# A change to a kernel

A Trainium2 kernel in Tile for eight cores. Each change is traced through the code before it is run; then its result is given, and at the end why.

## The inputs

From the reference program:

~~~python
kernel_name = 'mk_conv_preact_d2_conv_nchw8_71512b'
_drawn_inputs = setup_float32
def setup_float32(seed: int = 0):
    np.random.seed(seed)
    _w = jnp.asarray
    def _rec_inputs():
        import jax
        import jax.numpy as jnp
        _gk = jax.random.key(0)
        x = -9.629e-05 + 1 * jax.random.normal(jax.random.fold_in(_gk, 1), (8, 8, 1024, 1024), jnp.float32)
        return x
    x = _rec_inputs()
    def _L0_conv_setup():
        import jax, jax.numpy as jnp
        import numpy as np
        import math
        B, C_IN, C_OUT = (32, 8, 8)
        H, W = (1024, 1024)
        KH, KW = (3, 3)
        STRIDE = 1
        PAD = 1
        key = jax.random.key(0)
        k1, k2, k3 = jax.random.split(key, 3)
        stdv = math.sqrt(1.0 / (C_IN * KH * KW))
        x = jax.random.normal(k1, (B, C_IN, H, W), dtype=jnp.float32)
        weight = jax.random.uniform(k2, (C_OUT, C_IN, KH, KW), dtype=jnp.float32, minval=-stdv, maxval=stdv)
        bias = jax.random.uniform(k3, (C_OUT,), dtype=jnp.float32, minval=-stdv, maxval=stdv)
        return {'input': x, 'weight': weight, 'bias': bias}
    _L0_conv_all = _L0_conv_setup()
    _L0_conv_in = {k: v for k, v in _L0_conv_all.items() if k in ('weight', 'bias', )}
    del _L0_conv_all
    def _L1_conv_setup():
        import jax, jax.numpy as jnp
        import numpy as np
        key = jax.random.key(0)
        k1, k2, k3 = jax.random.split(key, 3)
        x = jax.random.normal(k1, (16, 8, 1024, 1024), dtype=jnp.float32)
        weight = jax.random.normal(k2, (8, 8, 3, 3), dtype=jnp.float32) * 0.1
        bias = jax.random.normal(k3, (8,), dtype=jnp.float32) * 0.1
        return {'x': x, 'weight': weight, 'bias': bias}
    _L1_conv_all = _L1_conv_setup()
    _L1_conv_in = {k: v for k, v in _L1_conv_all.items() if k in ('weight', 'bias', )}
    del _L1_conv_all
    return {
        "x": x,
        "L0_conv_weight": _L0_conv_in["weight"],
        "L0_conv_bias": _L0_conv_in["bias"],
        "L1_conv_weight": _L1_conv_in["weight"],
        "L1_conv_bias": _L1_conv_in["bias"],
    }
def setup_float32(seed=0):
    import zlib
    import numpy as np
    out = dict(_drawn_inputs(seed))
    spreads = {}
    factors = {}
    for name, (base, spread) in spreads.items():
        noise = np.random.default_rng([zlib.crc32(name.encode()), seed]).standard_normal(out[name].shape)
        drawn = base * np.exp(spread * noise) if base else spread * noise
        out[name] = jnp.asarray(drawn.astype(out[name].dtype))
    for name, factor in factors.items():
        out[name] = (out[name] * factor).astype(out[name].dtype)
    return out
def setup_inputs():
    return {k: jnp.asarray(v).astype(jnp.bfloat16) for k, v in setup_float32(0).items()}
~~~

## The kernel

This version passes the check below.

~~~python
import numpy as np
import concourse.bass as bass
from concourse import mybir
from concourse.expressions import smax, smin
from concourse.libnrt import PhysicalAddress, get_dma_mask_from_physical, logical_to_physical_core_id
BF = mybir.dt.bfloat16
F32 = mybir.dt.float32
A = mybir.ActivationFunctionType
ALU = mybir.AluOpType
ET = mybir.EngineType
AX = mybir.AxisListType
NIMG = 8
C = 1024
CP = 1026
RING = 6
NORM = float(2 * 1024 * 1024)
PHYS = [[logical_to_physical_core_id(lg, nid, trn_type="TRN2") for lg in range(128)] for nid in range(2)]
GROUPS = [list(range(8))]
class Geo:
    def __init__(self, rows, nb, col):
        self.rows, self.nb, self.col = rows, nb, col
        self.off = 136 if rows == 146 else 116
        self.own = 8 if rows == 146 else 4
        self.order = list(range(1, nb - 1)) + [0, nb - 1]
        ng = rows // 16
        self.groups = []
        for g in [*range(1, ng), 0]:
            self.groups.append((16 * g, 16, self.pieces(16 * g, 16)))
        if rows % 16:
            self.groups.append((16 * ng, 4, self.pieces(16 * ng, 4)))
        else:
            self.groups.append(self.groups.pop(ng - 2))
        pos = {b: k for k, b in enumerate(self.order)}
        self.ready = [max(pos[b] for b, *_ in ps) for _, _, ps in self.groups]
    def pieces(self, r0, n):
        out, r = [], r0
        while r < r0 + n:
            last = r >= 12 * (self.nb - 1)
            b = self.nb - 1 if last else r // 12
            j = r - self.off if last else r % 12
            k = min(12 - j, r0 + n - r)
            out.append((b, j, k, r - r0))
            r += k
        return out
G8 = Geo(128, 11, 24)
G7 = Geo(146, 13, 0)
ACTPOS = (1, 3, 6, 8)
def geo(i):
    return G8 if i < 2 else G7
def input_shard_spec():
    return {}
def _tables():
    p = np.arange(128)
    row, ch = p // 8, p % 8
    grp = ch // 2
    onehot = (grp[:, None] == np.arange(4)[None, :]).astype(np.float32)
    core = np.zeros((8, 128, 56), np.float32)
    def own(idx, lo, up):
        j = row - idx
        return ((j >= lo) & (j < up)).astype(np.float32)[:, None] * onehot
    for pid in range(8):
        for g, w, last in ((G7, pid - 1, 6), (G8, pid, 7)):
            o = g.col
            m = np.ones((128, 4), np.float32)
            if w == 0:
                m[row < 2, 0] = 0
                m[row < 1, 2] = 0
            if w == last:
                m[row >= 14, 1] = 0
                m[row == 13, 3] = 0
            core[pid, :, o:o + 4] = m
            core[pid, :, o + 4:o + 8] = 1 - m
            if w < 0:
                continue
            hi = 12 if g is G8 or w == last else 10
            core[pid, :, o + 8:o + 12] = own(2, 0, 12) * ((g.nb - 1) * 1024 / NORM)
            core[pid, :, o + 12:o + 16] = own(2, g.own, hi) * (1024 / NORM)
            core[pid, :, o + 16:o + 20] = own(1, 0, 12) / NORM
            core[pid, :, o + 20:o + 24] = own(1, g.own, hi) / NORM
        core[pid, :, 48:52] = own(2, 0, 12) / NORM
        core[pid, :, 52:56] = own(2, 0, 12) * ((G8.nb - 1 - len(ACTPOS)) * 1024 / NORM)
    mask = np.zeros((128, 3, 14), np.float32)
    ident = np.zeros((128, 3, 112), np.float32)
    for kh in range(3):
        for o in range(14):
            mask[row - o == kh, kh, o] = 1
    for o in range(14):
        for c in range(8):
            ident[(row == o + 1) & (ch == c), 1, o * 8 + c] = 1
    shared = np.concatenate([mask.reshape(128, -1), ident.reshape(128, -1)], 1)
    sel = np.zeros((4, 128), np.float32)
    sel[grp, p] = 1
    rep = np.zeros((8, 128), np.float32)
    rep[ch, p] = 1
    return core, shared, sel, rep
def kernel(tc, ins, outs):
    nc = tc.nc
    x, out = ins["x"], outs[0]
    core_np, shared_np, sel_np, rep_np = _tables()
    bf = np.dtype(mybir.dt.np(BF))
    d_core = nc.inline_tensor(core_np, name="d_core")
    d_shared = nc.inline_tensor(shared_np.astype(bf), name="d_shared")
    d_sel = nc.inline_tensor(sel_np, name="d_sel")
    d_rep = nc.inline_tensor(rep_np.astype(bf), name="d_rep")
    pid = nc.sync.partition_id()
    base7 = nc.sync.snap(smax(pid - 1, 0) * 146)
    base8 = nc.sync.snap(pid * 128)
    from contextlib import ExitStack
    with ExitStack() as es:
        pool = es.enter_context(tc.sbuf_pool(name="big", bufs=1))
        small = es.enter_context(tc.sbuf_pool(name="small", bufs=2))
        psum = es.enter_context(tc.psum_pool(name="psum", bufs=3))
        psmall = es.enter_context(tc.psum_pool(name="psmall", bufs=2))
        es.enter_context(tc.manual_schedule(engines={ET.Pool, ET.SP, ET.PE, ET.Activation, ET.DVE}))
        X = [pool.tile([128, 13, CP], BF, name=f"x{q}") for q in range(2)]
        Y = [pool.tile([112, 13, CP], BF, name=f"y{q}") for q in range(2)]
        L = [pool.tile([128, 7, CP], BF, name=f"land{q}") for q in range(RING)]
        core = pool.tile([128, 56], F32, name="core")
        shared = pool.tile([128, 42 + 336], BF, name="shared")
        sel = pool.tile([4, 128], F32, name="sel")
        rep = pool.tile([8, 128], BF, name="rep")
        wc = [pool.tile([8, 73], BF, name=f"wc{q}") for q in range(2)]
        T = [pool.tile([128, 3, 112], BF, name="T0"), pool.tile([128, 3, 96], BF, name="T1")]
        rs_ = [pool.tile([128, 73], F32, name=f"rs{q}") for q in range(2)]
        eps = pool.tile([128, 1], F32, name="eps")
        junk = pool.tile([128, C], BF, name="junk")
        junk2 = pool.tile([128, C], BF, name="junk2")
        zero = pool.tile([128, 512], BF, name="zero")
        recv = [pool.tile([4, 8, 2], F32, name=f"recv{q}") for q in range(2)]
        dummy = pool.tile([128, 1], F32, name="dummy")
        nc.vector.memset(eps[:], 1e-5)
        nc.vector.memset(zero[:], 0.0)
        for q in range(2):
            nc.gpsimd.memset(X[q][:, G8.nb:13, :], 0.0)
        nc.scalar.dma_start(out=shared[:], in_=d_shared[:])
        nc.scalar.dma_start(out=rep[:], in_=d_rep[:])
        for q, nm in enumerate(("L0", "L1")):
            with nc.allow_non_contiguous_dma(reason="tiny weights"):
                nc.scalar.dma_start(out=wc[q][:, 0:72].rearrange("i (k o) -> i k o", o=8), in_=ins[f"{nm}_conv_weight"][:].rearrange("o i kh kw -> i (kh kw) o"))
                nc.scalar.dma_start(out=wc[q][:, 72:73], in_=ins[f"{nm}_conv_bias"][:].unsqueeze(1))
        nc.scalar.dma_start(out=core[:], in_=d_core[bass.ds(nc.scalar.partition_id(), 1)].rearrange("a p f -> (a p) f"))
        nc.scalar.dma_start(out=sel[:], in_=d_sel[:])
        nc.scalar.activation(dummy[:], eps[:], A.Sqrt)
        def load(i):
            g = geo(i)
            base = base8 if g is G8 else base7
            xt = X[i % 2]
            xv = x[i].rearrange("c r w -> r c w")
            def go():
                for b in g.order:
                    if b == 0:
                        nc.sync.dma_start(out=xt[16:128, 0, 1:1025], in_=xv[bass.ds(base, 14)])
                        nc.sync.dma_start(out=xt[0:16, 0, 1:1025], in_=xv[bass.ds(smax(base - 2, 0), 2)])
                    elif b == g.nb - 1:
                        nc.sync.dma_start(out=xt[0:112, b, 1:1025], in_=xv[bass.ds(base + (g.off - 2), 14)])
                        nc.sync.dma_start(out=xt[112:128, b, 1:1025], in_=xv[bass.ds(smin(base + (g.off + 12), 1022), 2)])
                    else:
                        nc.sync.dma_start(out=xt[:, b, 1:1025], in_=xv[bass.ds(base + (12 * b - 2), 16)])
            if i < 2:
                go()
            else:
                with tc.If(pid > 0):
                    go()
        load(0)
        load(1)
        masks = shared[:, 0:42].rearrange("p (k o) -> p k o", k=3)
        ident = shared[:, 42:378].rearrange("p (k m) -> p k m", k=3)
        def warm(n):
            ps = psum.tile([128, C], F32, name="ps", tag="conv")
            for _ in range(n):
                nc.tensor.matmul(ps[:, 0:512], lhsT=zero[:, 0:128], rhs=zero[:], start=True, stop=True)
        def spread(q):
            r = psmall.tile([128, 128], F32, name="r", tag="ps")
            nc.tensor.matmul(r[:, 0:73], lhsT=rep[:], rhs=wc[q][:], start=True, stop=True)
            nc.scalar.activation(rs_[q][:], r[:, 0:73], A.Identity)
        def build(q):
            no = 14 if q == 0 else 12
            t = T[q][:].rearrange("p k (o c) -> p k o c", c=8)
            tmp = small.tile([128, 3, no * 8], BF, name="tmp", tag="tmp", bufs=1)
            tv = tmp[:].rearrange("p k (o c) -> p k o c", c=8)
            for kh in range(3):
                mb = masks[:, kh, 0:no].unsqueeze(2).to_broadcast([128, no, 8])
                for kw in range(3):
                    rb = rs_[q][:, kh * 24 + kw * 8:kh * 24 + kw * 8 + 8].unsqueeze(1).to_broadcast([128, no, 8])
                    nc.gpsimd.tensor_tensor((t if kh == 0 else tv)[:, kw], mb, rb, ALU.mult)
                if kh:
                    nc.gpsimd.tensor_tensor(T[q][:], T[q][:], tmp[:], ALU.add)
        def bn_new():
            return small.tile([128, 13, 2, 6], F32, name="bn", tag="bn", bufs=2)
        def bn_block(i, bn, b):
            for h in range(2):
                nc.vector.bn_stats(bn[:, b, h, :], X[i % 2][:, b, 1 + 512 * h:513 + 512 * h])
        def bn_end(i, bn):
            nb = geo(i).nb
            ag = small.tile([128, 2, 2], F32, name="ag", tag="ag")
            nc.vector.bn_aggr(ag[:, 0, :], bn[:, 0:nb - 1].rearrange("p a b s -> p (a b s)"))
            nc.vector.bn_aggr(ag[:, 1, :], bn[:, nb - 1].rearrange("p b s -> p (b s)"))
            sq = small.tile([128, 2], F32, name="sq", tag="sq")
            nc.vector.tensor_tensor(sq[:], ag[:, :, 0], ag[:, :, 0], ALU.mult)
            nc.vector.tensor_tensor(ag[:, :, 1], ag[:, :, 1], sq[:], ALU.add)
            o = geo(i).col
            return [(ag[:, 0, :], o + 8), (ag[:, 1, :], o + 12)]
        nx = [0]
        def exchange(parts):
            pr = psmall.tile([128, 128], F32, name="pr", tag="ps")
            mine = small.tile([4, 2], F32, name="mine", tag="mine")
            k = parts[0][0].shape[0]
            for j, (ap, o) in enumerate(parts):
                nc.tensor.matmul(pr[0:4, 0:2], lhsT=core[0:k, o:o + 4], rhs=ap, start=j == 0, stop=j == len(parts) - 1)
            nc.vector.tensor_copy(mine[:], pr[0:4, 0:2])
            return send_stats(mine)
        def exchange_y(i, acc):
            g = geo(i)
            nb = g.nb
            pr = psmall.tile([128, 128], F32, name="pr", tag="ps")
            mine = small.tile([4, 2], F32, name="mine", tag="mine")
            prv = pr[0:4, 0:2 * nb].rearrange("p (b s) -> p b s", s=2)
            nc.tensor.matmul(prv[:, 0:nb - 1], lhsT=core[0:112, g.col + 16:g.col + 20], rhs=acc[:, 0:nb - 1, :], start=True, stop=True)
            nc.tensor.matmul(prv[:, nb - 1], lhsT=core[0:112, g.col + 20:g.col + 24], rhs=acc[:, nb - 1, :], start=True, stop=True)
            nc.vector.tensor_reduce(out=mine[:], in_=prv.rearrange("p b s -> p s b"), axis=AX.X, op=ALU.add)
            return send_stats(mine)
        def send_stats(mine):
            rv = recv[nx[0] % 2]
            nx[0] += 1
            with tc.collective(replica_groups=GROUPS, shared_outs=[rv[:]], sems=1, stream="st") as cc:
                inc = cc.remote_dma_broadcast_einops(rv[:], mine[:], remote_sem=cc.sems[0], repeat="R p f -> S p R f")
                cc.wait_inc(cc.sems[0], inc, acquire=[rv[:]])
            return rv
        def prep(i, rv, q):
            g = geo(i)
            kk, mm = (128, 112) if q == 0 else (112, 96)
            pb = psmall.tile([128, 128], F32, name="pb", tag="ps")
            nc.tensor.matmul(pb[:, 0:16], lhsT=sel[:], rhs=rv[:].rearrange("p r s -> p (r s)"), start=True, stop=True)
            dst = (X if q == 0 else Y)[i % 2]
            st = small.tile([128, 8], F32, name="st", tag="st", bufs=4)
            nc.vector.tensor_reduce(out=st[:, 0:2], in_=pb[:, 0:16].rearrange("p (r s) -> p s r", s=2), axis=AX.X, op=ALU.add)
            nc.vector.scalar_tensor_tensor(out=st[:, 2:3], in0=st[:, 0:1], scalar=st[:, 0:1], in1=st[:, 1:2], op0=ALU.mult, op1=ALU.subtract)
            nc.vector.tensor_scalar(st[:, 2:3], st[:, 2:3], -1.0, 0.0, ALU.mult, ALU.max)
            nc.scalar.activation(st[:, 3:4], st[:, 2:3], A.Sqrt, bias=eps[:])
            hl = small.tile([128, 2], BF, name="hl", tag="hl", bufs=4)
            nc.vector.tensor_copy(hl[:, 0:1], st[:, 0:1])
            nc.vector.tensor_copy(dst[0:kk, 0:g.nb, 0:CP:CP - 1], hl[0:kk, 0:1].unsqueeze(2).to_broadcast([kk, g.nb, 2]))
            nc.vector.tensor_tensor(hl[:, 1:2], st[:, 0:1], hl[:, 0:1], ALU.subtract)
            nc.vector.reciprocal(st[:, 4:5], st[:, 3:4])
            w = small.tile([128, 3, 112], BF, name="w", tag="w", bufs=4)
            for kw in range(3):
                nc.vector.scalar_tensor_tensor(out=w[0:kk, kw, 0:mm], in0=T[q][0:kk, kw], scalar=st[0:kk, 4:5], in1=ident[0:kk, kw, 0:mm], op0=ALU.mult, op1=ALU.add)
            nc.vector.tensor_tensor(st[:, 5:6], rs_[q][:, 72:73], st[:, 0:1], ALU.add)
            nc.vector.tensor_scalar(st[:, 6:8], core[:, g.col + 4 + 2 * q:g.col + 6 + 2 * q], hl[:, 0:1], None, ALU.mult)
            return dict(i=i, q=q, w=w, st=st, hl=hl, pb=pb, c=None)
        def prep_tail(P):
            i, q, w, st, hl, pb = P["i"], P["q"], P["w"], P["st"], P["hl"], P["pb"]
            g = geo(i)
            kk, mm = (128, 112) if q == 0 else (112, 96)
            dst = (X if q == 0 else Y)[i % 2]
            for j in range(6):
                kw, s = j // 2, j % 2
                nc.tensor.matmul(pb[0:mm, 32:33], lhsT=w[0:kk, kw, 0:mm], rhs=hl[0:kk, s:s + 1], start=j == 0, stop=j == 5)
            c = small.tile([112, 1], F32, name="c", tag="c", bufs=4)
            nc.vector.tensor_tensor(c[0:mm], st[0:mm, 5:6], pb[0:mm, 32:33], ALU.subtract)
            lo, up = (0, 16) if q == 0 else (0, 8)
            l = g.nb - 1
            m = g.col + 2 * q
            nc.vector.tensor_scalar(dst[lo:up, 0, :], dst[lo:up, 0, :], core[lo:up, m:m + 1], st[lo:up, 6:7], ALU.mult, ALU.add)
            nc.vector.tensor_scalar(dst[96:kk, l, :], dst[96:kk, l, :], core[96:kk, m + 1:m + 2], st[96:kk, 7:8], ALU.mult, ALU.add)
            P["c"] = c
        def conv(P, b):
            i, q, w = P["i"], P["q"], P["w"]
            src = (X if q == 0 else Y)[i % 2]
            kk, mm = (128, 112) if q == 0 else (112, 96)
            ps = psum.tile([128, C], F32, name="ps", tag="conv")
            for kw in range(3):
                for h in range(2):
                    nc.tensor.matmul(ps[0:mm, h * 512:h * 512 + 512], lhsT=w[0:kk, kw, 0:mm], rhs=src[0:kk, b, h * 512 + kw:h * 512 + kw + 512], start=kw == 0, stop=kw == 2)
            if P["c"] is None:
                prep_tail(P)
            return ps
        def c0blk(P, acc, b):
            ps = conv(P, b)
            yb = Y[P["i"] % 2][:, b, 1:1025]
            nc.scalar.activation(yb, ps[0:112], A.Identity, bias=P["c"][:], accum_out=acc[:, b, 0:1])
            nc.vector.scalar_tensor_tensor(out=junk[0:112], in0=yb, scalar=1.0, in1=yb, op0=ALU.mult, op1=ALU.mult, accum_out=acc[:, b, 1:2])
        def c1blk(P, b):
            ps = conv(P, b)
            nc.scalar.activation(Y[P["i"] % 2][0:96, b, 1:1025], ps[0:96], A.Identity, bias=P["c"][0:96])
        ns = [0]
        def step(i, grp, split=False):
            g = geo(i)
            r0, n, pieces = grp
            k = ns[0]
            ns[0] += 1
            land = L[k % RING]
            yt = Y[i % 2]
            with tc.collective(replica_groups=GROUPS, shared_outs=[land[:]], sems=2, stream=f"s{k % 4}") as cc:
                for arm in tc.SwitchCoreId([ET.Pool], n=256):
                    ph = PHYS[arm.node_id_4 & 1]
                    r = arm.logical % 8
                    root = arm.logical - r
                    tgt = PhysicalAddress.from_phys(ph[root])
                    if r == 0:
                        cc.wait_entry_barrier(synchronizes=[land[:]])
                        for q, (a, z) in enumerate(((0, 3), (3, 7))):
                            inc = sum(bin(get_dma_mask_from_physical(ph[root + s + 1], ph[root])).count("1") for s in range(a, z))
                            cc.wait_inc(cc.sems[q], inc, acquire=[land[:, a:z]])
                    else:
                        m = get_dma_mask_from_physical(arm.pa.phys, tgt.phys)
                        sem = cc.sems[0 if r <= 3 else 1].sem
                        pcs = [([yt[8 * j:8 * (j + c), b]], [bass.Dst(land[8 * d:8 * (d + c), r - 1], rid=tgt.rid, pnc=tgt.pnc, write_sem=sem)]) for b, j, c, d in pieces]
                        cc.remote_dma_fused([bass.RemoteDMATransfer(dma_engine_mask=m, pieces=pcs)])
            ov = out[i].rearrange("c r w -> r c w")
            def store(s):
                first = (s + 1 if g is G8 else s) * g.rows + r0
                rows = n if n == 16 or s == 6 else 2
                nc.sync.dma_start(out=ov[first:first + rows], in_=land[0:8 * rows, s, 1:1025])
            def local():
                if g is G8:
                    for b, j, c, d in pieces:
                        nc.sync.dma_start(out=ov[r0 + d:r0 + d + c], in_=yt[8 * j:8 * (j + c), b, 1:1025])
            with tc.If(pid == 0):
                local()
                for s in range(3 if split else 7):
                    store(s)
            if split:
                with tc.If(pid == 0):
                    for s in range(3, 7):
                        store(s)
        spread(0)
        warm(16)
        spread(1)
        bn = bn_new()
        accx = small.tile([128, 2, len(ACTPOS)], F32, name="accx", tag="accx", bufs=1)
        g = geo(0)
        for k, b in enumerate(g.order):
            if k in ACTPOS:
                j = ACTPOS.index(k)
                xb = X[0][:, b, 1:1025]
                nc.scalar.activation(junk2[:], xb, A.Identity, accum_out=accx[:, 0, j:j + 1])
                nc.scalar.activation(junk2[:], xb, A.Square, accum_out=accx[:, 1, j:j + 1])
            else:
                bn_block(0, bn, b)
        build(0)
        warm(12)
        ag = small.tile([128, 3, 2], F32, name="ag0", tag="ag0", bufs=1)
        bnp = small.tile([128, G8.nb, 12], F32, name="bnp", tag="bnp", bufs=1)
        dv = [b for k, b in enumerate(g.order[:-1]) if k not in ACTPOS]
        for j, b in enumerate(dv):
            nc.gpsimd.tensor_copy(bnp[:, j, :], bn[:, b].rearrange("p h s -> p (h s)"))
        nc.vector.tensor_reduce(out=ag[:, 2, :], in_=accx[:], axis=AX.X, op=ALU.add)
        nc.vector.bn_aggr(ag[:, 0, :], bnp[:, 0:len(dv)].rearrange("p a s -> p (a s)"))
        nc.vector.bn_aggr(ag[:, 1, :], bn[:, g.nb - 1].rearrange("p b s -> p (b s)"))
        sq = small.tile([128, 2], F32, name="sq", tag="sq")
        nc.vector.tensor_tensor(sq[:], ag[:, 0:2, 0], ag[:, 0:2, 0], ALU.mult)
        nc.vector.tensor_tensor(ag[:, 0:2, 1], ag[:, 0:2, 1], sq[:], ALU.add)
        rv = exchange([(ag[:, 0, :], 52), (ag[:, 1, :], g.col + 12), (ag[:, 2, :], 48)])
        bn1 = bn_new()
        o1 = list(geo(1).order)
        for _ in range(2):
            bn_block(1, bn1, o1.pop(0))
        warm(8)
        P0 = prep(0, rv, 0)
        warm(6)
        build(1)
        acc = small.tile([112, 13, 2], F32, name="acc", tag="acc")
        for k, b in enumerate(g.order):
            c0blk(P0, acc, b)
            if k in (2, 5, 8):
                bn_block(1, bn1, o1.pop(0))
        load(2)
        rv = exchange_y(0, acc)
        for _ in range(2):
            bn_block(1, bn1, o1.pop(0))
        warm(8)
        P1 = prep(0, rv, 1)
        warm(6)
        bnx = bn1
        left = o1
        for i in range(NIMG):
            g = geo(i)
            todo = list(zip(g.ready, g.groups))
            done = [0]
            more = i + 1 < NIMG
            def c1(n):
                for _ in range(n):
                    if done[0] == g.nb:
                        return
                    c1blk(P1, g.order[done[0]])
                    while todo and todo[0][0] <= done[0]:
                        step(i, todo.pop(0)[1], split=i == 0 and len(todo) == len(g.groups) - 1)
                    done[0] += 1
            if more:
                if i == 0:
                    c1(2)
                for b in left:
                    bn_block(i + 1, bnx, b)
                rv = exchange(bn_end(i + 1, bnx))
                c1(2)
                P0 = prep(i + 1, rv, 0)
                c1(1)
                acc = small.tile([112, 13, 2], F32, name="acc", tag="acc")
                gn = geo(i + 1)
                if i + 2 < NIMG:
                    bnx = bn_new()
                    left = list(geo(i + 2).order)
                else:
                    left = []
                n1 = g.nb - 4 - done[0]
                sent = 0
                for k, b in enumerate(gn.order):
                    c0blk(P0, acc, b)
                    if left:
                        bn_block(i + 2, bnx, left.pop(0))
                    want = (k + 1) * n1 // gn.nb
                    c1(want - sent)
                    sent = want
                if i + 3 < NIMG:
                    load(i + 3)
                rv = exchange_y(i + 1, acc)
                c1(3)
                P1n = prep(i + 1, rv, 1)
                c1(99)
                P1 = P1n
            else:
                c1(99)
~~~

## The check

Each version is built for the chip and then run in the instruction-level simulator with its race detector on. The run must end, and the outputs must be finite and agree with the reference within bounds. A version can fail by a data race, a semaphore race, a deadlock, NaN or inf, wrong values, a read of memory that it has not written, or a refusal by the build. The simulator fills memory that was never written with NaN and refuses most reads of bytes that still belong to an earlier tile. Tile gives a tile its slot at its first write; tiles of one tag take their slots in the order in which the code first writes them, while other ready work may be reordered; a deadlock over slots is found when the kernel is built.

## Change 1, to the kernel above

~~~diff
--- before.py
+++ after.py
@@ -130,17 +130,17 @@
         dummy = pool.tile([128, 1], F32, name="dummy")
         nc.vector.memset(eps[:], 1e-5)
         nc.vector.memset(zero[:], 0.0)
-        for q in range(2):
-            nc.gpsimd.memset(X[q][:, G8.nb:13, :], 0.0)
+        nc.scalar.activation(dummy[:], eps[:], A.Sqrt)
+        def weights(eng, q, nm):
+            with nc.allow_non_contiguous_dma(reason="tiny weights"):
+                eng.dma_start(out=wc[q][:, 0:72].rearrange("i (k o) -> i k o", o=8), in_=ins[f"{nm}_conv_weight"][:].rearrange("o i kh kw -> i (kh kw) o"))
+                eng.dma_start(out=wc[q][:, 72:73], in_=ins[f"{nm}_conv_bias"][:].unsqueeze(1))
+        nc.scalar.dma_start(out=rep[:], in_=d_rep[:])
+        weights(nc.scalar, 0, "L0")
         nc.scalar.dma_start(out=shared[:], in_=d_shared[:])
-        nc.scalar.dma_start(out=rep[:], in_=d_rep[:])
-        for q, nm in enumerate(("L0", "L1")):
-            with nc.allow_non_contiguous_dma(reason="tiny weights"):
-                nc.scalar.dma_start(out=wc[q][:, 0:72].rearrange("i (k o) -> i k o", o=8), in_=ins[f"{nm}_conv_weight"][:].rearrange("o i kh kw -> i (kh kw) o"))
-                nc.scalar.dma_start(out=wc[q][:, 72:73], in_=ins[f"{nm}_conv_bias"][:].unsqueeze(1))
-        nc.scalar.dma_start(out=core[:], in_=d_core[bass.ds(nc.scalar.partition_id(), 1)].rearrange("a p f -> (a p) f"))
-        nc.scalar.dma_start(out=sel[:], in_=d_sel[:])
-        nc.scalar.activation(dummy[:], eps[:], A.Sqrt)
+        weights(nc.gpsimd, 1, "L1")
+        nc.gpsimd.dma_start(out=core[:], in_=d_core[bass.ds(nc.gpsimd.partition_id(), 1)].rearrange("a p f -> (a p) f"))
+        nc.gpsimd.dma_start(out=sel[:], in_=d_sel[:])
         def load(i):
             g = geo(i)
             base = base8 if g is G8 else base7
@@ -187,9 +187,9 @@
                     nc.gpsimd.tensor_tensor(T[q][:], T[q][:], tmp[:], ALU.add)
         def bn_new():
             return small.tile([128, 13, 2, 6], F32, name="bn", tag="bn", bufs=2)
-        def bn_block(i, bn, b):
+        def bn_block(i, bn, b, slot=None):
             for h in range(2):
-                nc.vector.bn_stats(bn[:, b, h, :], X[i % 2][:, b, 1 + 512 * h:513 + 512 * h])
+                nc.vector.bn_stats(bn[:, b if slot is None else slot, h, :], X[i % 2][:, b, 1 + 512 * h:513 + 512 * h])
         def bn_end(i, bn):
             nb = geo(i).nb
             ag = small.tile([128, 2, 2], F32, name="ag", tag="ag")
@@ -284,14 +284,40 @@
             ps = conv(P, b)
             nc.scalar.activation(Y[P["i"] % 2][0:96, b, 1:1025], ps[0:96], A.Identity, bias=P["c"][0:96])
         ns = [0]
-        def step(i, grp, split=False):
-            g = geo(i)
+        pending = []
+        def arrivals(root, ph):
+            return [sum(bin(get_dma_mask_from_physical(ph[root + s + 1], ph[root])).count("1") for s in range(a, z)) for a, z in ((0, 3), (3, 7))]
+        def stores(i, grp, land, split):
+            g = geo(i)
+            r0, n, pieces = grp
+            ov = out[i].rearrange("c r w -> r c w")
+            def full(s):
+                first = (s + 1 if g is G8 else s) * g.rows + r0
+                nc.sync.dma_start(out=ov[first:first + 16], in_=land[:, s, 1:1025])
+            def tail():
+                for r in range(2):
+                    rows = out[i][:, r0 + r:r0 + r + 6 * 146 + 1:146].rearrange("c s w -> s c w")
+                    nc.sync.dma_start(out=rows, in_=land[56 * r:56 * r + 56, 0, 1:1025])
+                nc.sync.dma_start(out=ov[1022:1024], in_=land[112:128, 0, 1:1025])
+            with tc.If(pid == 0):
+                if n == 16:
+                    for s in range(3 if split else 7):
+                        full(s)
+                else:
+                    tail()
+            if split:
+                with tc.If(pid == 0):
+                    for s in range(3, 7):
+                        full(s)
+        def step(i, grp, lag):
             r0, n, pieces = grp
             k = ns[0]
             ns[0] += 1
             land = L[k % RING]
             yt = Y[i % 2]
             with tc.collective(replica_groups=GROUPS, shared_outs=[land[:]], sems=2, stream=f"s{k % 4}") as cc:
+                pending.append((cc, i, grp, land))
+                due = [pending.pop(0) for _ in range(len(pending) - lag)]
                 for arm in tc.SwitchCoreId([ET.Pool], n=256):
                     ph = PHYS[arm.node_id_4 & 1]
                     r = arm.logical % 8
@@ -299,37 +325,37 @@
                     tgt = PhysicalAddress.from_phys(ph[root])
                     if r == 0:
                         cc.wait_entry_barrier(synchronizes=[land[:]])
-                        for q, (a, z) in enumerate(((0, 3), (3, 7))):
-                            inc = sum(bin(get_dma_mask_from_physical(ph[root + s + 1], ph[root])).count("1") for s in range(a, z))
-                            cc.wait_inc(cc.sems[q], inc, acquire=[land[:, a:z]])
+                        for c2, _, g2, l2 in due:
+                            for q, inc in enumerate(arrivals(root, ph)):
+                                c2.wait_inc(c2.sems[q], inc, acquire=[l2[:, 0:3] if q == 0 else l2[:, 3:7]] if g2[1] == 16 else [l2[:, 0]])
                     else:
                         m = get_dma_mask_from_physical(arm.pa.phys, tgt.phys)
-                        sem = cc.sems[0 if r <= 3 else 1].sem
-                        pcs = [([yt[8 * j:8 * (j + c), b]], [bass.Dst(land[8 * d:8 * (d + c), r - 1], rid=tgt.rid, pnc=tgt.pnc, write_sem=sem)]) for b, j, c, d in pieces]
-                        cc.remote_dma_fused([bass.RemoteDMATransfer(dma_engine_mask=m, pieces=pcs)])
-            ov = out[i].rearrange("c r w -> r c w")
-            def store(s):
-                first = (s + 1 if g is G8 else s) * g.rows + r0
-                rows = n if n == 16 or s == 6 else 2
-                nc.sync.dma_start(out=ov[first:first + rows], in_=land[0:8 * rows, s, 1:1025])
-            def local():
-                if g is G8:
+                        sem = cc.sems[0].sem
+                        if n == 16:
+                            moves = [(b, j, c, 8 * d, r - 1) for b, j, c, d in pieces]
+                        else:
+                            ((b, j, _, _),) = pieces
+                            moves = [(b, j + q, 1, 56 * q + 8 * (r - 1), 0) for q in range(2)]
+                            if r == 7:
+                                moves.append((b, j + 2, 2, 112, 0))
+                        pcs = [([yt[8 * j:8 * (j + c), b]], [bass.Dst(land[p:p + 8 * c, t], rid=tgt.rid, pnc=tgt.pnc, write_sem=sem)]) for b, j, c, p, t in moves]
+                        cc.remote_dma_fused([bass.RemoteDMATransfer(dma_engine_mask=m, pieces=pcs)], local_sem=cc.sems[1])
+                        cc.wait_inc(cc.sems[1], bin(m).count("1"), acquire_for_writing=[p[0][0] for p in pcs], block_collective=k >= 74)
+            if geo(i) is G8:
+                ov = out[i].rearrange("c r w -> r c w")
+                with tc.If(pid == 0):
                     for b, j, c, d in pieces:
                         nc.sync.dma_start(out=ov[r0 + d:r0 + d + c], in_=yt[8 * j:8 * (j + c), b, 1:1025])
-            with tc.If(pid == 0):
-                local()
-                for s in range(3 if split else 7):
-                    store(s)
-            if split:
-                with tc.If(pid == 0):
-                    for s in range(3, 7):
-                        store(s)
+            for _, i2, g2, l2 in due:
+                stores(i2, g2, l2, k == 0)
         spread(0)
         warm(16)
         spread(1)
+        build(0)
+        g = geo(0)
+        dv = [b for k, b in enumerate(g.order[:-1]) if k not in ACTPOS]
         bn = bn_new()
         accx = small.tile([128, 2, len(ACTPOS)], F32, name="accx", tag="accx", bufs=1)
-        g = geo(0)
         for k, b in enumerate(g.order):
             if k in ACTPOS:
                 j = ACTPOS.index(k)
@@ -337,87 +363,86 @@
                 nc.scalar.activation(junk2[:], xb, A.Identity, accum_out=accx[:, 0, j:j + 1])
                 nc.scalar.activation(junk2[:], xb, A.Square, accum_out=accx[:, 1, j:j + 1])
             else:
-                bn_block(0, bn, b)
-        build(0)
+                bn_block(0, bn, b, dv.index(b) if b in dv else None)
         warm(12)
         ag = small.tile([128, 3, 2], F32, name="ag0", tag="ag0", bufs=1)
-        bnp = small.tile([128, G8.nb, 12], F32, name="bnp", tag="bnp", bufs=1)
-        dv = [b for k, b in enumerate(g.order[:-1]) if k not in ACTPOS]
-        for j, b in enumerate(dv):
-            nc.gpsimd.tensor_copy(bnp[:, j, :], bn[:, b].rearrange("p h s -> p (h s)"))
+        nc.vector.bn_aggr(ag[:, 0, :], bn[:, 0:len(dv)].rearrange("p a b s -> p (a b s)"))
+        nc.vector.bn_aggr(ag[:, 1, :], bn[:, g.nb - 1].rearrange("p b s -> p (b s)"))
         nc.vector.tensor_reduce(out=ag[:, 2, :], in_=accx[:], axis=AX.X, op=ALU.add)
-        nc.vector.bn_aggr(ag[:, 0, :], bnp[:, 0:len(dv)].rearrange("p a s -> p (a s)"))
-        nc.vector.bn_aggr(ag[:, 1, :], bn[:, g.nb - 1].rearrange("p b s -> p (b s)"))
         sq = small.tile([128, 2], F32, name="sq", tag="sq")
         nc.vector.tensor_tensor(sq[:], ag[:, 0:2, 0], ag[:, 0:2, 0], ALU.mult)
         nc.vector.tensor_tensor(ag[:, 0:2, 1], ag[:, 0:2, 1], sq[:], ALU.add)
         rv = exchange([(ag[:, 0, :], 52), (ag[:, 1, :], g.col + 12), (ag[:, 2, :], 48)])
         bn1 = bn_new()
         o1 = list(geo(1).order)
-        for _ in range(2):
-            bn_block(1, bn1, o1.pop(0))
-        warm(8)
+        bn_block(1, bn1, o1.pop(0))
+        warm(3)
         P0 = prep(0, rv, 0)
-        warm(6)
+        warm(4)
         build(1)
+        for q in range(2):
+            nc.gpsimd.memset(X[q][:, G8.nb:13, :], 0.0)
         acc = small.tile([112, 13, 2], F32, name="acc", tag="acc")
         for k, b in enumerate(g.order):
             c0blk(P0, acc, b)
-            if k in (2, 5, 8):
+            if k in (1, 3, 5):
                 bn_block(1, bn1, o1.pop(0))
         load(2)
+        warm(8)
         rv = exchange_y(0, acc)
-        for _ in range(2):
-            bn_block(1, bn1, o1.pop(0))
-        warm(8)
+        bn_block(1, bn1, o1.pop(0))
+        warm(5)
         P1 = prep(0, rv, 1)
         warm(6)
-        bnx = bn1
-        left = o1
         for i in range(NIMG):
             g = geo(i)
             todo = list(zip(g.ready, g.groups))
             done = [0]
-            more = i + 1 < NIMG
             def c1(n):
                 for _ in range(n):
                     if done[0] == g.nb:
                         return
                     c1blk(P1, g.order[done[0]])
                     while todo and todo[0][0] <= done[0]:
-                        step(i, todo.pop(0)[1], split=i == 0 and len(todo) == len(g.groups) - 1)
+                        grp = todo.pop(0)[1]
+                        lag = 0 if ns[0] < 2 else 1 if ns[0] < 4 else 2
+                        step(i, grp, 0 if i == NIMG - 1 and not todo else lag)
                     done[0] += 1
-            if more:
-                if i == 0:
-                    c1(2)
-                for b in left:
-                    bn_block(i + 1, bnx, b)
-                rv = exchange(bn_end(i + 1, bnx))
+            if i == 0:
                 c1(2)
-                P0 = prep(i + 1, rv, 0)
+                for b in o1:
+                    bn_block(1, bn1, b)
+                rv = exchange(bn_end(1, bn1))
+                c1(2)
+                P0 = prep(1, rv, 0)
                 c1(1)
-                acc = small.tile([112, 13, 2], F32, name="acc", tag="acc")
-                gn = geo(i + 1)
-                if i + 2 < NIMG:
-                    bnx = bn_new()
-                    left = list(geo(i + 2).order)
-                else:
-                    left = []
-                n1 = g.nb - 4 - done[0]
-                sent = 0
-                for k, b in enumerate(gn.order):
-                    c0blk(P0, acc, b)
-                    if left:
-                        bn_block(i + 2, bnx, left.pop(0))
-                    want = (k + 1) * n1 // gn.nb
-                    c1(want - sent)
-                    sent = want
-                if i + 3 < NIMG:
-                    load(i + 3)
-                rv = exchange_y(i + 1, acc)
-                c1(3)
-                P1n = prep(i + 1, rv, 1)
+            if i + 1 == NIMG:
                 c1(99)
-                P1 = P1n
-            else:
-                c1(99)
+                break
+            acc = small.tile([112, 13, 2], F32, name="acc", tag="acc")
+            gn = geo(i + 1)
+            ahead = i + 2 < NIMG
+            left = list(geo(i + 2).order) if ahead else []
+            bnx = bn_new() if ahead else None
+            n1, sent = g.nb - 5 - done[0], 0
+            for k, b in enumerate(gn.order):
+                c0blk(P0, acc, b)
+                if left:
+                    bn_block(i + 2, bnx, left.pop(0))
+                want = (k + 1) * n1 // gn.nb
+                c1(want - sent)
+                sent = want
+            if i + 3 < NIMG:
+                load(i + 3)
+            rv = exchange_y(i + 1, acc)
+            for b in left:
+                bn_block(i + 2, bnx, b)
+            c1(2)
+            if ahead:
+                rx = exchange(bn_end(i + 2, bnx))
+            c1(2)
+            P1n = prep(i + 1, rv, 1)
+            if ahead:
+                P0 = prep(i + 2, rx, 0)
+            c1(99)
+            P1 = P1n
~~~

### Trace

1. Hunks in order.
 - Setup: the `X` memsets leave the prologue. The dummy Sqrt comes first. `rep`, `wc[0]` and `shared` stay on the Activation queue; `wc[1]`, `core` and `sel` go to the Pool queue.
 - `bn_block` gains `slot`.
 - `step` is split into `arrivals`, `stores` and `step(i, grp, lag)`, with a `pending` list. It touches `L[k % RING]`, two semaphores per collective and streams `s0` to `s3`. Four-row groups get a packed layout in slot 0. Senders gain `local_sem=cc.sems[1]` and a wait on it.
 - Prologue: `build(0)` moves earlier, `bnp` is gone, warm counts change, and the memsets move after `build(1)`.
 - Main loop: the exchange for image i+2 and its `prep` move into trip i, so two exchanges and two preps stand together.

2. Do the moved loads still come before their readers? `spread(0)` reads `rep` and `wc[0]`, `spread(1)` reads `wc[1]`, `build` reads `shared`, and the first `exchange` reads `core`. All are tiles written by earlier lines, under the same names. `eps` is written by `nc.vector.memset(eps[:], 1e-5)` before the dummy Sqrt. None of these DMAs is a transpose, which the Trainium skill forbids on the Pool queue. Nothing is wrong here.

3. Do the late memsets hit live data? `G8.nb` is 11, so blocks 11 and 12 are cleared. Images 0 and 1 load only blocks 0 to 10. `load(2)`, the first writer of blocks 11 and 12, is written after the memsets, and the first reader is `bn_block(2, ...)`. The line `load(2)` after the c0 loop closes it.

4. Statistics of image 0. The order is 1..9, 0, 10. `ACTPOS` (1,3,6,8) takes blocks 2, 4, 7, 9, so `dv` is [1,3,5,6,8,0], slots 0 to 5. Block 10 is not in `dv` and goes to slot 10. `bn[:, 0:len(dv)]` reads six written slots and `bn[:, g.nb - 1]` reads slot 10. Column 52 is scaled by 11-1-4 = 6 blocks. The numbers agree.
 For image 1, 1+3+1 blocks are popped and six remain in `o1`, which trip i=0 finishes.

5. PSUM slots of tag `ps`, two buffers. Trip i takes `pr` (exchange_y), `pr` (exchange), `pb` for P1n and `pb` for P0. Both `pb` tiles stay live until `prep_tail`. In trip i=1, `n1` = 11-5-0 = 6. `c0blk` at k=0 runs P0's tail, and `want` = (k+1)*6//13 is first 1 at k=2, which runs P1's tail. The next `pr` comes after k=12, so both slots are free. In trip 0, P1's tail ran in `c1(2)`. Tag `w` with four buffers holds at most old P1, old P0, P1n and new P0. No slot cycle appears.

6. Are blocks of X overwritten early? `load(i + 3)` writes `X[(i+1) % 2]` after all `c0blk` of image i+1, its last readers. `left` for trip 0 has 13 entries, 11 consumed in the loop and 2 by `for b in left`. Thus `bn_end(2, bnx)` reads only written slots.

7. The lag. k=0 and 1 have lag 0, so each is its own `due`. k=2 has lag 1 and pending length 1: none due. k=3: k=2 is due. k=4 has lag 2 and pending [3,4]: none due. k=5: k=3 is due. Steps total 2*8+6*10 = 76; the last, k=75, has lag 0 and drains 73, 74 and 75. The landing buffer of k returns at k+6, after its stores at k+2 were emitted. How a closed collective's `c2.wait_inc` is treated is not in the printed lines.

8. The packed tail. For r0=144, `last` holds, b=12, j=144-136=8, k=4: one piece, so the unpacking fits. Sender r writes 8 partitions at 8(r-1) and 56+8(r-1); r=7 adds 112:128. The store slice from 144+r runs through 1020+r in steps of 146, seven rows. Rows 1022 and 1023 follow. Layout and stores agree.

9. The semaphores of a step. The senders have
 `sem = cc.sems[0].sem`
 for every r from 1 to 7, passed as `write_sem=sem`. The old line was `cc.sems[0 if r <= 3 else 1].sem`. The root still runs
 `for q, inc in enumerate(arrivals(root, ph)): c2.wait_inc(c2.sems[q], inc, ...)`
 where `arrivals` sums mask bits over `((0, 3), (3, 7))`: senders 1 to 3 for q=0 and senders 4 to 7 for q=1.
 Is there another writer of the root's `sems[1]`? `local_sem=cc.sems[1]` stands only in the `else` arm, and the matching `cc.wait_inc(cc.sems[1], bin(m).count("1"), ...)` is the sender's own wait. The root issues no remote DMA, so nothing printed raises its `sems[1]`.

10. Step k=0 by hand. Let each sender have e_r mask bits. The root's `sems[0]` receives e_1+...+e_7, while its first wait asks for e_1+e_2+e_3. Seven senders are not ordered with each other, so increments of senders 4 to 7 can meet part of that wait in place of some of 1 to 3. The remaining increments arrive with no order against the wait. The Trainium skill warns that a DMA's semaphore counts engines finishing independently, and that two DMAs in flight on one semaphore let a wait pass before the first has landed. The passing code waited for the full sum on each semaphore, so it had no such choice.

11. What follows from it at k=0? `acquire=[l2[:, 0:3]]` grants slots 0 to 2, and `full(s)` for s in 0..2 may read a slot whose sender has not landed. The root's Pool goes on to the second wait, `sems[1]` for e_4+...+e_7 with value 0. It never passes: with lag 0 at k=0 the root's Pool stops there, and later statistics collectives would stop too. So two faults come from one line: an ambiguous wait on `sems[0]`, then an endless wait on `sems[1]`.

12. Weighing. Slots, layouts, statistics and loads close. The routing of all seven senders to `sems[0]` does not. The ambiguous wait stands first in the root's instruction order, and its mismatch exists on every schedule. A hang shows itself only once nothing else can move, after the surplus increments have reached `sems[0]`. A race detector that is on would be expected to report the semaphore first; should it stay silent, the run would deadlock on `sems[1]`. The forecast is a semaphore race at step 0, with a hang as the close alternative.

Verdict before the run: it fails with a semaphore race (chance of passing: 3 in 100).

### Result

The version failed with a semaphore race.

~~~text
concourse.bass_interp.WorkerRaceCondition: Worker process crashed during simulation: 1 (exit code 1)
Worker 1 raised bass_rust.SemaphoreRace: SP (I-132562) waits for semaphore $103 collective_2_88 >= 48, which can be met by core 4 (I-527) (incremented it to 8), core 6 (I-523) (incremented it to 16), core 2 (I-536) (incremented it to 32), core 1 (I-534) (incremented it to 48) and also by core 1 (I-534) (incremented it to 48), core 7 (I-525) (incremented it to 56), core 5 (I-529) (incremented it to 64), core 3 (I-538) (incremented it to 80): on hardware the wait may pass after either.
~~~

## Trying a fix

Step 10 found it: 48 is senders 1 to 3 at 16 each; senders 4 to 7 add 8 each, reaching 80. The root must wait once for the whole sum. Restoring the old routing would mix arrivals with the join's padding for `local_sem` on `sems[1]` once lagged.

~~~diff
--- before.py
+++ after.py
@@ -327,6 +327,5 @@
                         cc.wait_entry_barrier(synchronizes=[land[:]])
                         for c2, _, g2, l2 in due:
-                            for q, inc in enumerate(arrivals(root, ph)):
-                                c2.wait_inc(c2.sems[q], inc, acquire=[l2[:, 0:3] if q == 0 else l2[:, 3:7]] if g2[1] == 16 else [l2[:, 0]])
+                            c2.wait_inc(c2.sems[0], sum(arrivals(root, ph)), acquire=[l2[:]] if g2[1] == 16 else [l2[:, 0]])
                     else:
                         m = get_dma_mask_from_physical(arm.pa.phys, tgt.phys)
~~~

All seven senders raise `sems[0]`, and the store now waits for 80, so no subset can meet it. On the root `sems[1]` keeps only the join's padding, so later writes of Y have an unambiguous count. The first store gives up its early release. The remaining risk is the lagged `c2.wait_inc` on a closed collective, with semaphores perhaps reused by its stream, and the new packed tail, neither of which the first run reached. Chance of passing: 77 in 100.

The patched version passed the check.

The run confirms that one full-sum wait passes the simulator's check; it was not run on a chip. The patch cures the fault. "The root must wait once" is too strong: the code before the change kept both partial waits, each on a semaphore with its own senders. The separate count for slots 0 to 2 is gone in every 16-row group, not only in the first step. The two `tc.If` blocks under `split` now wait for the same count. The claim about restoring the old routing was not tested.

## Why change 1 failed

Where remote DMAs raise the semaphore, a wait for at least a count is safe only if each increment it leaves out is ordered after it, or after the increments it counted. Before the change each semaphore had its own senders and its full sum.

On a chip the run would be harmed as well: in the printed order 48 is reached before core 3 increments, and core 3 fills slot 2 (`r - 1`), so `full(2)` can store data that has not landed.

The trace in hindsight. The forecast of the trace was right. Steps 9 and 10 decided it.

Step 11 is false in "the root's Pool stops there": the root's `c2.wait_inc`, on a collective's `sems` and without `block_collective`, executes nothing and itself holds no engine. The unfed count on `sems[1]` would hold SP's stores of slots 3 to 6 and the end of the kernel. The step's sentence before it, that the root's Pool goes on to a second wait, rests on the same mistake. The endless wait itself is real in the code, since every announced count is waited for at the end of the kernel, but the run ended on the race first; the patched version no longer announces that count.

Step 7 left open how a closed collective's `c2.wait_inc` is treated; the patched version keeps that call and passed.

To carry over. When a change sends several cores' remote DMAs to one semaphore, check that every announced count on it includes each sender whose increments nothing orders after the wait or after the counted increments, and that each other announced semaphore is still raised to its count on that core.
